# A change to a kernel

A Trainium2 kernel in Tile. Each change is traced through the code before it is run; then its result is given, and at the end why.

## The inputs

The reference program's inputs, by name, type and shape:

~~~text
x: float32 [16, 1024, 64]
adj: int32 [1024, 1024]
L0_gnn_W: float32 [64, 64]
L0_gnn_a: float32 [128, 1]
L1_gnn_w0: float32 [1, 1]
L1_gnn_b0: float32 [1]
L1_gnn_wa: float32 [64]
L1_gnn_ba: float32 [64]
L2_gnn_W: float32 [64, 64]
L2_gnn_a: float32 [128, 1]
L3_gnn_Wh: float32 [4, 64, 64]
L3_gnn_bh: float32 [4, 64]
L3_gnn_Wo: float32 [64, 256]
L3_gnn_bo: float32 [64]
L3_gnn_gamma: float32 [64]
L3_gnn_beta: float32 [64]
~~~

## The kernel

This version passes the check below.

~~~python
from contextlib import ExitStack
import concourse.bass as bass
import concourse.tile as tile
from concourse import bass_isa, mybir
from concourse.masks import make_identity
from concourse._compat import with_exitstack
F32 = mybir.dt.float32
BF16 = mybir.dt.bfloat16
F32R = mybir.dt.float32r
I32 = mybir.dt.int32
AF = mybir.ActivationFunctionType
ALU = mybir.AluOpType
AX = mybir.AxisListType
P = 128
FLT_MAX = 3.4028234e38
LN_EPS = 1e-5
ALPHA = 0.2
INV_SQRT2 = 0.7071067811865476
HEADROOM = 60.0
BIG = 2.0**53
PLAG = 3
@with_exitstack
def kernel_body(
    ctx: ExitStack,
    tc: tile.TileContext,
    x: bass.AP,
    adj: bass.AP,
    L0_W: bass.AP,
    L0_a: bass.AP,
    L1_w0: bass.AP,
    L1_b0: bass.AP,
    L1_wa: bass.AP,
    L1_ba: bass.AP,
    L2_W: bass.AP,
    L2_a: bass.AP,
    L3_Wh: bass.AP,
    L3_bh: bass.AP,
    L3_Wo: bass.AP,
    L3_bo: bass.AP,
    L3_gamma: bass.AP,
    L3_beta: bass.AP,
    out: bass.AP,
):
    nc = tc.nc
    B, N, D = x.shape
    C = N // P
    H = L3_Wh.shape[0]
    HD = H * D
    NP = HD // P
    GB = 4
    NG = B // GB
    HALF = N // 2
    CH = C // 2
    const = ctx.enter_context(tc.tile_pool(name="const", bufs=1))
    small = ctx.enter_context(tc.tile_pool(name="small", bufs=4))
    dram = ctx.enter_context(tc.tile_pool(name="rows", bufs=4, space=bass.MemoryType.DRAM))
    PSUM = bass.MemoryType.PSUM
    early = ExitStack()
    xpool = early.enter_context(tc.tile_pool(name="x", bufs=1))
    xg = []
    for g in range(NG):
        t = xpool.tile([P, C, GB, D], F32, tag=f"x{g}", name=f"x{g}")
        xg.append(t)
    def xb(b):
        return xg[b // GB][:, :, b % GB, :]
    def load_x(b):
        nc.scalar.dma_start(xb(b), x[b].rearrange("(p c) d -> p c d", c=C))
    ident = const.tile([P, P], F32, tag="ident", name="ident")
    make_identity(nc, ident)
    identb = const.tile([P, P], BF16, tag="identb", name="identb")
    nc.vector.tensor_copy(identb, ident)
    identr = const.tile([P, P], F32R, tag="identr", name="identr")
    nc.vector.tensor_copy(identr, ident)
    ones = const.tile([P, P], F32, tag="ones", name="ones")
    nc.vector.memset(ones, 1.0)
    ones2 = const.tile([2, P], F32R, tag="ones2", name="ones2")
    nc.vector.tensor_copy(ones2, ones[:2])
    neg_half = {}
    for n in ((C,), (C, 2)):
        t = const.tile([P, *n], F32, tag=f"neg_half{len(n)}", name=f"neg_half{len(n)}")
        nc.vector.memset(t, -0.5)
        neg_half[n] = t
    headroom = const.tile([P, 1], F32, tag="headroom", name="headroom")
    nc.vector.memset(headroom, HEADROOM)
    def row_bc(ap, n, name):
        t = const.tile([P, n], F32, tag=name, name=name)
        nc.scalar.dma_start(t, ap.partition_broadcast(P))
        return t
    def bc_last(ap, n):
        return ap.unsqueeze(2).to_broadcast([P, ap.shape[1], n])
    def bc_mid(ap, n):
        return ap.unsqueeze(1).to_broadcast([P, n, ap.shape[1]])
    def normalized(y, dst, n, sq):
        def bc(t):
            return t.unsqueeze(len(n) + 1).to_broadcast([P, *n, D])
        st = small.tile([P, *n], F32, tag="ln_sum", name="ln_sum")
        nc.vector.tensor_reduce(st, y, AX.X, ALU.add)
        mean = small.tile([P, *n], F32, tag="ln_mean", name="ln_mean")
        nc.vector.tensor_scalar(mean, st, 1.0 / D, None, ALU.mult)
        nc.gpsimd.tensor_tensor(y, y, bc(mean), ALU.subtract)
        nc.scalar.activation(sq, y, AF.Square)
        vs = small.tile([P, *n], F32, tag="ln_vs", name="ln_vs")
        nc.vector.tensor_reduce(vs, sq, AX.X, ALU.add)
        ve = small.tile([P, *n], F32, tag="ln_ve", name="ln_ve")
        nc.vector.tensor_scalar(ve, vs, 1.0 / D, LN_EPS, ALU.mult, ALU.add)
        rstd = small.tile([P, *n], F32, tag="ln_rstd", name="ln_rstd")
        nc.gpsimd.tensor_tensor(rstd, ve, neg_half[n], ALU.pow)
        nc.gpsimd.tensor_tensor(dst, y, bc(rstd), ALU.mult)
    def leaky(dst, v):
        nc.vector.scalar_tensor_tensor(dst, v, ALPHA, v, ALU.mult, ALU.max)
    masks = [const.tile([P, N], BF16, tag=f"mask{c}", name=f"mask{c}") for c in range(C)]
    empty = const.tile([P, C], F32, tag="empty", name="empty")
    cap = const.tile([P, C], F32, tag="cap", name="cap")
    def pair_features(pool, ps, p):
        pt = ps.tile([P, N], F32, tag="o", name=f"pxT_{p}")
        for c in range(C):
            xs = xg[2 * p // GB][:, c, 2 * p % GB : 2 * p % GB + 2, :].rearrange("p b d -> p (b d)")
            nc.tensor.transpose(pt[:, c * P : (c + 1) * P], xs, ident)
        xT = pool.tile([P, N], F32, tag="xT", name=f"xT_{p}")
        nc.scalar.copy(xT, pt)
        return xT
    E = D + 3
    def gat_weights(pool, ps, W, a, name):
        w = pool.tile([P, 2, E], F32, tag="w", name=f"{name}_w", bufs=1)
        nc.vector.memset(w, 0.0)
        w2 = pool.tile([P, 2, P], F32, tag="w2", name=f"{name}_w2", bufs=1)
        nc.vector.memset(w2, 0.0)
        a_sb = pool.tile([D, 2], F32, tag="a", name=f"{name}_a", bufs=1)
        nc.scalar.dma_start(a_sb, a.rearrange("(t o) u -> o (t u)", o=D))
        wT = pool.tile([D, 2, D], F32, tag="wT", name=f"{name}_wT", bufs=1)
        for i in range(2):
            nc.scalar.dma_start(w[i * D : (i + 1) * D, i, :D], W)
        pt = ps.tile([P, HALF], F32, tag="m", name=f"{name}_pt")
        nc.tensor.transpose(pt[:D, :D], w[:D, 0, :D], ident[:D, :D])
        for i in range(2):
            nc.vector.tensor_copy(wT[:, i, :], pt[:D, :D])
        pa = ps.tile([P, HALF], F32, tag="m", name=f"{name}_pa")
        nc.tensor.matmul(pa[:, :2], wT.rearrange("p i d -> p (i d)"), a_sb, start=True, stop=True)
        wa = pool.tile([P, 2], F32, tag="wa", name=f"{name}_wa", bufs=1)
        nc.vector.tensor_copy(wa, pa[:, :2])
        for i in range(2):
            rows = slice(i * D, (i + 1) * D)
            nc.vector.tensor_copy(w[rows, i, D + 1 :], wa[rows])
            nc.vector.tensor_scalar(w2[rows, i, :], ones[rows, :], wa[rows, 1:2], None, ALU.mult)
        return w, w2
    def gat_layer(pool, ps, W, a, MT, name, to=None):
        w, w2 = gat_weights(pool, ps, W, a, name)
        junk = pool.tile([P, N], BF16, tag="junk", name=f"{name}_junk", bufs=1)
        pairs, st = {}, {}
        def prepare(p):
            xT = pair_features(pool, ps, p)
            hw = pool.tile([P, C, 2, E], F32, tag="hw", name=f"hw_{name}_{p}", bufs=3)
            for c0 in range(0, C, 3):
                n = min(3, C - c0)
                ph = ps.tile([P, HALF], F32, tag="m", name="ph")
                for j in range(n):
                    nc.tensor.matmul(
                        ph[:, j * 2 * E : (j + 1) * 2 * E], xT[:, (c0 + j) * P : (c0 + j + 1) * P],
                        w.rearrange("p i e -> p (i e)"), start=True, stop=True,
                    )
                nc.scalar.copy(
                    hw[:, c0 : c0 + n].rearrange("p c i e -> p (c i e)"), ph[:, : n * 2 * E]
                )
            nc.gpsimd.memset(hw[:, :, :, D : D + 1], 1.0)
            s2s = small.tile([P, C, 2], F32, tag="s2s", name=f"s2s_{name}_{p}")
            nc.vector.tensor_scalar(s2s, hw[:, :, :, D + 2], ALPHA, None, ALU.mult)
            pairs[p] = (xT, hw, s2s)
        def s2_rows(b):
            xT = pairs[b // 2][0]
            pk = ps.tile([P, N], F32, tag="s2", name=f"s2_{name}_{b}")
            for h in range(2):
                cols = slice(h * HALF, (h + 1) * HALF)
                nc.tensor.matmul(pk[:, cols], w2[:, b % 2, :], xT[:, cols], start=True, stop=True)
            mx = small.tile([P, C], F32, tag="mx", name=f"mx_{name}_{b}")
            st[b] = dict(s2=pk, mx=mx)
        def top(b, ic):
            nc.vector.tensor_tensor_reduce(
                out=junk, in0=st[b]["s2"], in1=masks[ic], scale=1.0, scalar=-FLT_MAX,
                op0=ALU.add, op1=ALU.max, accum_out=st[b]["mx"][:, ic : ic + 1],
            )
        def shifts(b):
            s1 = pairs[b // 2][1][:, :, b % 2, D + 1]
            m = small.tile([P, C], F32, tag="m", name="m")
            nc.vector.tensor_tensor(m, s1, st[b]["mx"], ALU.add)
            leaky(m, m)
            nc.vector.tensor_tensor(m, m, cap, ALU.min)
            u = small.tile([P, C], F32, tag="u", name="u")
            nc.vector.tensor_tensor(u, s1, m, ALU.subtract)
            cat = small.tile([P, 3, C], F32, tag="cat", name="cat")
            nc.vector.tensor_copy(cat[:, 0, :].bitcast(F32R), u)
            nc.vector.tensor_tensor(cat[:, 1, :], u, cat[:, 0, :], ALU.subtract)
            nc.vector.scalar_tensor_tensor(cat[:, 2, :], s1, ALPHA, m, ALU.mult, ALU.subtract)
            pt = ps.tile([P, HALF], F32, tag="m", name="pcat")
            nc.tensor.transpose(pt[: 3 * C, :P], cat.rearrange("p t c -> p (t c)"), ident)
            ct = pool.tile([3 * C, P], F32, tag="ct", name="ct")
            nc.vector.tensor_copy(ct, pt[: 3 * C, :P])
            rows = dram.tile([3, N], F32, tag="rows", name=f"rows_{name}_{b}")
            nc.sync.dma_start(rows.rearrange("t (c q) -> (t c) q", q=P), ct)
            u2 = pool.tile([2, N], F32R, tag="u2", name="u2")
            nc.sync.dma_start(u2.bitcast(F32), rows[:2])
            v = pool.tile([P, N], F32, tag="v", name="v")
            nc.sync.dma_start(v, rows[2].partition_broadcast(P))
            st[b].update(u2=u2, v=v)
        def u_rows(b):
            pu = ps.tile([P, N], F32, tag="u", name=f"u_{name}_{b}")
            for h in range(2):
                cols = slice(h * HALF, (h + 1) * HALF)
                nc.tensor.matmul(pu[:, cols], ones2, st[b]["u2"][:, cols], start=True, stop=True)
            st[b]["u"] = pu
        def tile_exp(b, k):
            _, hw, s2s = pairs[b // 2]
            i = b % 2
            q = pool.tile([P, N], F32, tag="q", name="q", bufs=3)
            nc.scalar.activation(q, st[b]["v"], AF.Identity, bias=s2s[:, k, i : i + 1])
            e = pool.tile([P, N], F32, tag="e", name="e", bufs=5)
            nc.vector.scalar_tensor_tensor(
                e, st[b]["u"], hw[:, k, i, D + 2 : D + 3], q, ALU.add, ALU.max
            )
            nc.gpsimd.tensor_tensor(e, e, MT[:, k, :], ALU.add)
            nc.scalar.activation(e, e, AF.Exp)
            return e
        def product(b, k, e):
            hw = pairs[b // 2][1]
            if k == 0:
                st[b]["o"] = ps.tile([P, N], F32, tag="o", name=f"o_{name}_{b}")
            for h in range(2):
                cols = slice(h * HALF, (h + 1) * HALF)
                nc.tensor.matmul(
                    st[b]["o"][: D + 1, cols], hw[:, k, b % 2, : D + 1], e[:, cols],
                    start=(k == 0), stop=(k == C - 1),
                )
        def finish(b):
            o = st.pop(b)["o"]
            oT = pool.tile([D + 1, N], F32, tag="oT", name="oT")
            nc.scalar.copy(oT, o[: D + 1, :])
            v = pool.tile([P, C, D], F32, tag="y", name="y")
            for h in range(2):
                pb_ = ps.tile([P, HALF], F32, tag="m", name="pb")
                pb = pb_[:, : CH * (D + 1)].rearrange("p (c d) -> p c d", d=D + 1)
                for j in range(CH):
                    c = h * CH + j
                    nc.tensor.transpose(pb[:, j, :], oT[:, c * P : (c + 1) * P], ident[: D + 1, : D + 1])
                rt = small.tile([P, CH], F32, tag="rt", name="rt")
                nc.vector.reciprocal(rt, pb[:, :, D])
                nc.vector.tensor_tensor(v[:, h * CH : (h + 1) * CH], pb[:, :, :D], bc_last(rt, D), ALU.mult)
            m = pool.tile([P, C, D], F32, tag="z", name="z")
            nc.scalar.activation(m, v, AF.Exp)
            nc.vector.tensor_scalar(m, m, 1.0, -1.0, ALU.min, ALU.add)
            vf, mf = (t.rearrange("p c d -> p (c d)") for t in (v, m))
            nc.vector.scalar_tensor_tensor(vf, vf, 0.0, mf, ALU.max, ALU.add)
            nc.gpsimd.tensor_tensor(v, v, xb(b), ALU.add)
            normalized(v, xb(b), (C,), m)
            if to is not None:
                nc.sync.dma_start(to[b].rearrange("(p c) d -> p c d", c=C), xb(b))
        prepare(0)
        s2_rows(0)
        for ic in range(C):
            top(0, ic)
        shifts(0)
        s2_rows(1)
        for ic in range(C):
            top(1, ic)
        u_rows(0)
        prepare(1)
        for b in range(B):
            if b + 2 < B:
                s2_rows(b + 2)
            if b + 1 < B:
                shifts(b + 1)
            for k in range(C):
                e = tile_exp(b, k)
                if b + 2 < B:
                    top(b + 2, k)
                product(b, k, e)
                if k == 0 and b > 0:
                    finish(b - 1)
                if k == 3 and b % 2 == 1 and b + 3 < B:
                    prepare((b + 3) // 2)
            if b + 1 < B:
                u_rows(b + 1)
        finish(B - 1)
    class PsGat:
        def __init__(self, stack):
            self.pool = stack.enter_context(tc.tile_pool(name="psg", bufs=1, space=PSUM))
        def tile(self, shape, dtype, tag, name):
            return self.pool.tile(shape, dtype, tag=tag, name=name, bufs=2 if tag == "m" else 1)
    mt_pool = early.enter_context(tc.tile_pool(name="mt", bufs=1))
    MT = mt_pool.tile([P, C, N], BF16, tag="mt", name="mt")
    with ExitStack() as st0:
        psg = PsGat(st0)
        with tc.tile_pool(name="stage", bufs=3) as stage:
            adj_v = adj.rearrange("(p c) n -> c p n", c=C)
            for c in range(C):
                a_sb = stage.tile([P, N], I32, tag="adj", name=f"adj{c}")
                nc.sync.dma_start(a_sb, adj_v[c])
                if c < 2:
                    load_x(c)
                nc.vector.tensor_scalar(
                    masks[c].rearrange("p (k q) -> p k q", k=C),
                    a_sb.rearrange("p (q k) -> p k q", k=C), 0.0, -BIG, ALU.is_le, ALU.mult,
                )
                pt = psg.tile([P, C, P], BF16, tag="m", name="pmT")
                for k in range(C):
                    nc.tensor.transpose(pt[:, k, :], masks[c][:, k * P : (k + 1) * P], identb)
                nc.scalar.copy(MT[:, :, c * P : (c + 1) * P], pt)
                nc.vector.tensor_reduce(empty[:, c : c + 1], masks[c], AX.X, ALU.max)
            for b in range(2, B):
                load_x(b)
            nc.vector.tensor_scalar(cap, empty, 2.0, BIG, ALU.mult, ALU.add)
            nc.vector.tensor_scalar(empty, empty, -1.0 / BIG, None, ALU.mult)
        with tc.tile_pool(name="l0", bufs=2) as l0:
            gat_layer(l0, psg, L0_W, L0_a, MT, "l0")
    w0 = row_bc(L1_w0.rearrange("a b -> (a b)"), 1, "w0")
    b0 = row_bc(L1_b0, 1, "b0")
    wa = row_bc(L1_wa, D, "wa")
    ba = row_bc(L1_ba, D, "ba")
    c0 = const.tile([P, 1], F32, tag="c0", name="c0")
    nc.vector.tensor_scalar(c0, w0, INV_SQRT2, None, ALU.mult)
    LB = 2
    LD = LB * D
    with tc.tile_pool(name="l1", bufs=1) as l1, tc.tile_pool(name="ps1", bufs=4, space=PSUM) as ps1:
        gT = l1.tile([P, C, N], F32R, tag="gT", name="gT")
        for k in range(C):
            nc.vector.tensor_scalar(gT[:, k, :], MT[:, k, :], 0.0, None, ALU.is_equal)
        def channels(g):
            xs = xg[g * LB // GB][:, :, g * LB % GB : g * LB % GB + LB, :]
            z = l1.tile([P, C, LB, D], F32, tag="z", name=f"z{g}")
            nc.scalar.activation(z, xs, AF.Identity, scale=c0, bias=b0)
            zf = z.rearrange("p c b d -> p (c b d)")
            t = l1.tile([P, C * LD], F32, tag="t", name=f"t{g}")
            nc.scalar.activation(t, zf, AF.Abs)
            nc.scalar.activation(t, t, AF.Exp, scale=-1.0)
            u = l1.tile([P, C * LD], F32, tag="u", name=f"u{g}")
            nc.vector.tensor_scalar(u, t, 1.0, None, ALU.add)
            lu = l1.tile([P, C * LD], F32, tag="lu", name=f"lu{g}")
            nc.scalar.activation(lu, u, AF.Ln)
            nc.vector.scalar_tensor_tensor(t, u, -1.0, t, ALU.add, ALU.subtract)
            nc.gpsimd.tensor_tensor(lu, lu, t, ALU.subtract)
            feat = l1.tile([P, C, LB, D], F32, tag="feat", name=f"feat{g}")
            nc.vector.scalar_tensor_tensor(
                feat.rearrange("p c b d -> p (c b d)"), zf, 0.0, lu, ALU.max, ALU.add
            )
            s = u.rearrange("p (n d) -> p n d", d=D)
            nc.gpsimd.tensor_tensor(
                s, feat.rearrange("p c b d -> p (c b) d"), bc_mid(wa, C * LB), ALU.mult
            )
            nc.gpsimd.tensor_tensor(s, s, bc_mid(ba, C * LB), ALU.add)
            s = u.rearrange("p (c f) -> p c f", c=C)
            top = l1.tile([P, LD], F32, tag="top", name=f"top{g}", bufs=2)
            nc.vector.tensor_reduce(top, s.rearrange("p c f -> p f c"), AX.X, ALU.max)
            gtop = l1.tile([P, LD], F32, tag="gtop", name=f"gtop{g}", bufs=2)
            nc.gpsimd.partition_all_reduce(gtop, top, P, bass_isa.ReduceOp.max)
            nc.vector.tensor_tensor(s, s, bc_mid(gtop, C), ALU.subtract)
            ef = l1.tile([P, C, LB, 2, D], F32, tag="ef", name=f"ef{g}")
            nc.scalar.activation(
                ef[:, :, :, 1, :], u.rearrange("p (c b d) -> p c b d", c=C, b=LB), AF.Exp, bias=headroom
            )
            nc.gpsimd.tensor_tensor(ef[:, :, :, 0, :], ef[:, :, :, 1, :], feat, ALU.mult)
            hi = l1.tile([P, C, LB * 2 * D], F32R, tag="efh", name=f"efh{g}", bufs=2)
            lo = l1.tile([P, C, LB * 2 * D], F32R, tag="efl", name=f"efl{g}", bufs=2)
            eff = ef.rearrange("p c b t d -> p c (b t d)")
            nc.scalar.copy(hi, eff)
            nc.vector.tensor_tensor(lo, eff, hi, ALU.subtract)
            fl = l1.tile([P, LD], F32, tag="fl", name=f"fl{g}", bufs=2)
            nc.vector.tensor_reduce(fl, feat.rearrange("p c b d -> p (b d) c"), AX.X, ALU.add)
            pf = ps1.tile([P, HALF], F32, tag="acc", name=f"pf{g}")
            nc.tensor.matmul(pf[:, :LD], ones, fl, start=True, stop=True)
            fs = l1.tile([P, LB, 2, D], F32, tag="fs", name=f"fs{g}", bufs=2)
            nc.vector.memset(fs[:, :, 1, :], float(N))
            nc.vector.tensor_copy(fs[:, :, 0, :], pf[:, :LD].rearrange("p (b d) -> p b d", b=LB))
            return xs, hi, lo, fs
        def weighted(g, xs, hi, lo, fs):
            y = l1.tile([P, C, LB, D], F32, tag="y", name=f"y{g}", bufs=2)
            for ic in range(C):
                po = ps1.tile([P, HALF], F32, tag="acc", name=f"po{g}_{ic}")[:, : LB * 2 * D]
                for k in range(C):
                    for part in (hi, lo):
                        nc.tensor.matmul(
                            po, gT[:, k, ic * P : (ic + 1) * P], part[:, k, :],
                            start=(k == 0 and part is hi), stop=(k == C - 1 and part is lo),
                        )
                nd = l1.tile([P, LB, 2, D], F32, tag="nd", name="nd", bufs=2)
                nc.vector.scalar_tensor_tensor(
                    nd.rearrange("p b t d -> p (b t d)"), fs.rearrange("p b t d -> p (b t d)"),
                    empty[:, ic : ic + 1], po, ALU.mult, ALU.add,
                )
                r = l1.tile([P, LB, D], F32, tag="r", name="r", bufs=2)
                nc.vector.reciprocal(r, nd[:, :, 1, :])
                nc.gpsimd.tensor_tensor(r, nd[:, :, 0, :], r, ALU.mult)
                nc.gpsimd.tensor_tensor(y[:, ic], r, xs[:, ic], ALU.add)
            sq = l1.tile([P, C, LB, D], F32, tag="sq", name=f"sq{g}")
            normalized(y, xs, (C, LB), sq)
        ahead = channels(0)
        for g in range(B // LB):
            now, ahead = ahead, channels(g + 1) if g + 1 < B // LB else None
            weighted(g, *now)
    x3 = dram.tile([B, N, D], F32, tag="x3", name="x3", bufs=1)
    with ExitStack() as st2:
        psg = PsGat(st2)
        with tc.tile_pool(name="l2", bufs=2) as l2:
            gat_layer(l2, psg, L2_W, L2_a, MT, "l2", x3)
    early.close()
    ps_s = ctx.enter_context(tc.tile_pool(name="ps_s", bufs=2, space=PSUM))
    ps_t = ctx.enter_context(tc.tile_pool(name="ps_t", bufs=3, space=PSUM))
    ps_a = ctx.enter_context(tc.tile_pool(name="ps_a", bufs=1, space=PSUM))
    l3 = ctx.enter_context(tc.tile_pool(name="l3", bufs=2))
    ep = ctx.enter_context(tc.tile_pool(name="ep", bufs=2))
    wl = l3.tile([P, NP, 2, D], F32, tag="wl", name="wl", bufs=1)
    for t in range(2):
        nc.scalar.dma_start(
            wl[:, :, t, :], L3_Wh.rearrange("h d c -> (h d) c").rearrange("(n p) c -> p n c", p=P)
        )
    whs = const.tile([P, 2, HD], F32R, tag="whs", name="whs")
    for n in range(NP):
        pt = ps_t.tile([P, HALF], F32, tag="t", name="pwh")
        nc.tensor.transpose(pt[:, :P], wl[:, n].rearrange("p t d -> p (t d)"), ident)
        cols = slice(n * P, (n + 1) * P)
        nc.vector.tensor_copy(whs[:, 0, cols], pt[:, :P])
        nc.vector.tensor_tensor(whs[:, 1, cols], pt[:, :P], whs[:, 0, cols], ALU.subtract)
    wo = l3.tile([D, HD], F32, tag="wo", name="wo", bufs=1)
    nc.scalar.dma_start(wo, L3_Wo)
    woT = const.tile([P, NP, 2, D], F32, tag="woT", name="woT")
    for n in range(NP):
        pt = ps_t.tile([P, HALF], F32, tag="t", name="pwo")
        nc.tensor.transpose(pt[:, :D], wo[:, n * P : (n + 1) * P], ident[:D, :D])
        for t in range(2):
            nc.vector.tensor_copy(woT[:, n, t, :], pt[:, :D])
    bh = const.tile([P, NP], F32, tag="bh", name="bh")
    nc.scalar.dma_start(bh, L3_bh.rearrange("h d -> (h d)").rearrange("(n p) -> p n", p=P))
    bo = row_bc(L3_bo, D, "bo")
    gamma = row_bc(L3_gamma, D, "gamma")
    beta = row_bc(L3_beta, D, "beta")
    other = const.tile([P, P], BF16, tag="other", name="other")
    nc.vector.tensor_scalar(other, ident, -1.0, 1.0, ALU.mult, ALU.add)
    for c in range(C):
        block = masks[c][:, c * P : (c + 1) * P]
        nc.vector.tensor_tensor(block, block, other, ALU.mult)
    lower = const.tile([P, 1], F32, tag="lower", name="lower")
    nc.vector.memset(lower[:D], 0.0)
    nc.vector.memset(lower[D:], 1.0)
    class Group:
        def __init__(self, hls, lhs, vs, qs, done):
            self.total = small.tile([P, 2, CH], F32, tag="total", name="total")
            self.done = done
            self.left = 2
            self.oT = [None, None]
            self.jobs = [
                dict(hl=hls[i], lh=lhs[i], v=vs[i], q=qs[i], group=self, at=i) for i in range(2)
            ]
    def stacks(name):
        hl = l3.tile([P, N], F32R, tag="hl", name=f"hl_{name}", bufs=4)
        lh = l3.tile([P, N], F32R, tag="lh", name=f"lh_{name}", bufs=4)
        return hl, lh
    def move(dst, src):
        nc.sync.dma_start(dst.bitcast(F32), src.bitcast(F32))
    xTs, zTs = {}, {}
    def features(b):
        xr = l3.tile([P, C, D], F32, tag="xr", name=f"xr_{b}", bufs=1)
        xhl = l3.tile([P, C, 2, D], F32R, tag="xhl", name=f"xhl_{b}", bufs=1)
        xT = l3.tile([P, N], F32R, tag="xT", name=f"xT_{b}", bufs=1)
        v = l3.tile([P, C, H, 2, D], F32R, tag="hv", name=f"hv_{b}")
        zTs[b] = l3.tile([P, NP, N], F32, tag="zT", name=f"zT_{b}", bufs=1)
        xTs[b] = (xT, v)
        def load():
            nc.sync.dma_start(xr, x3[b].rearrange("(p c) d -> p c d", c=C))
            nc.scalar.copy(xhl[:, :, 0, :], xr)
            nc.gpsimd.tensor_tensor(xhl[:, :, 1, :], xr, xhl[:, :, 0, :], ALU.subtract)
        def turn(q):
            pt = ps_t.tile([P, CH, P], F32R, tag="t", name="pxT")
            for j in range(CH):
                nc.tensor.transpose(
                    pt[:, j, :], xhl[:, q * CH + j].rearrange("p t d -> p (t d)"), identr
                )
            nc.scalar.copy(xT[:, q * HALF : (q + 1) * HALF], pt.rearrange("p c q -> p (c q)"))
        def values(c):
            ph = ps_t.tile([P, 2, H, D], F32, tag="t", name="phv")
            for j in range(2):
                for t in range(2):
                    nc.tensor.matmul(
                        ph[:, j].rearrange("p h d -> p (h d)"), xT[:, (c + j) * P : (c + j + 1) * P],
                        whs[:, t, :], start=(t == 0), stop=(t == 1),
                    )
            hf = l3.tile([P, 2, H, D], F32, tag="hf", name="hf", bufs=1)
            nc.scalar.copy(v[:, c : c + 2, :, 0, :], ph)
            nc.scalar.copy(hf, ph)
            nc.gpsimd.tensor_tensor(
                v[:, c : c + 2, :, 1, :], hf, v[:, c : c + 2, :, 0, :], ALU.subtract
            )
        return [load] + [lambda q=q: turn(q) for q in range(2)] + [
            lambda c=c: values(c) for c in range(0, C, 2)
        ]
    def pair(unit, b, n):
        def project():
            xT, v = xTs[b]
            ph = ps_s.tile([P, N], F32, tag="s", name=f"phT_{b}_{n}")
            for t in range(2):
                for h in range(2):
                    cols = slice(h * HALF, (h + 1) * HALF)
                    nc.tensor.matmul(
                        ph[:, cols], whs[:, t, n * P : (n + 1) * P], xT[:, cols],
                        start=(t == 0), stop=(t == 1),
                    )
            hi = l3.tile([P, N], F32R, tag="hi", name=f"hi_{b}_{n}", bufs=1)
            lo = l3.tile([P, N], F32R, tag="lo", name=f"lo_{b}_{n}", bufs=1)
            nc.scalar.copy(hi, ph)
            nc.vector.tensor_tensor(lo, ph, hi, ALU.subtract)
            hls, lhs = [], []
            for i in range(2):
                rows = slice(i * D, (i + 1) * D)
                hl, lh = stacks(f"{b}_{n}_{i}")
                move(hl[:D], hi[rows])
                move(hl[D:], lo[rows])
                move(lh[:D], lo[rows])
                move(lh[D:], hi[rows])
                hls.append(hl)
                lhs.append(lh)
            vs = [lambda k, i=i: v[:, k, 2 * n + i].rearrange("p t d -> p (t d)") for i in range(2)]
            for q in range(2):
                unit.append(Group(hls, lhs, vs, (q, q), lambda g, q=q: heads_out(b, n, q, g)))
        return ([] if n else features(b)) + [project]
    def outer(unit, b):
        hold = {}
        def project():
            zT = zTs.pop(b)
            ph = ps_s.tile([P, N], F32, tag="s", name=f"ph2T_{b}")
            for h in range(2):
                cols = slice(h * HALF, (h + 1) * HALF)
                for n in range(NP):
                    nc.tensor.matmul(
                        ph[:, cols], woT[:, n].rearrange("p t d -> p (t d)"), zT[:, n, cols],
                        start=(n == 0), stop=(n == NP - 1),
                    )
            half = l3.tile([P, N], F32R, tag="hi", name=f"half_{b}", bufs=1)
            nc.scalar.activation(half, ph, AF.Identity, scale=lower)
            hl, lh = stacks(f"{b}_o")
            nc.vector.tensor_tensor(hl, ph, half, ALU.subtract)
            move(lh[:D], hl[D:])
            move(lh[D:], hl[:D])
            v = l3.tile([P, C, P], F32R, tag="ov", name=f"ov_{b}")
            hold["hl"], hold["v"] = hl, v
            unit.append(
                Group((hl, hl), (lh, lh), [lambda k: v[:, k, :]] * 2, (0, 1), lambda g: outer_out(b, g))
            )
        def values(q):
            pt = ps_t.tile([P, CH, P], F32R, tag="t", name="pv")
            for j in range(CH):
                k = q * CH + j
                nc.tensor.transpose(pt[:, j, :], hold["hl"][:, k * P : (k + 1) * P], identr)
            nc.scalar.copy(hold["v"][:, q * CH : (q + 1) * CH, :], pt)
        return [project] + [lambda q=q: values(q) for q in range(2)]
    def folded(g):
        a, b = g.oT
        other = ep.tile([P, HALF], F32, tag="swap", name="swap")
        nc.sync.dma_start(other[:D], a[D:])
        nc.sync.dma_start(other[D:], b[:D])
        o = ep.tile([P, HALF], F32, tag="fold", name="fold")
        nc.gpsimd.tensor_tensor(o[:D], a[:D], other[:D], ALU.add)
        nc.gpsimd.tensor_tensor(o[D:], b[D:], other[D:], ALU.add)
        rt = small.tile([P, 2, CH], F32, tag="rt", name="rt")
        nc.vector.reciprocal(rt, g.total)
        return o, rt
    def heads_out(b, n, q, g):
        o, rt = folded(g)
        pt = ps_t.tile([P, HALF], F32, tag="t", name="prt")
        nc.tensor.transpose(pt[: 2 * CH, :P], rt.rearrange("p i r -> p (i r)"), ident)
        rT = small.tile([2 * CH, P], F32, tag="rT", name="rT", bufs=2)
        nc.scalar.copy(rT, pt[: 2 * CH, :P])
        rows = dram.tile([2, HALF], F32, tag="rt", name=f"rt_{b}_{n}_{q}")
        nc.sync.dma_start(rows.rearrange("i (r q) -> (i r) q", q=P), rT)
        r = ep.tile([P, HALF], F32, tag="r", name="r")
        for i in range(2):
            nc.sync.dma_start(r[i * D : (i + 1) * D], rows[i].partition_broadcast(D))
        nc.gpsimd.tensor_tensor(o, o, r, ALU.mult)
        nc.scalar.activation(o, o, AF.Identity, bias=bh[:, n : n + 1])
        leaky(zTs[b][:, n, q * HALF : (q + 1) * HALF], o)
    def outer_out(b, g):
        o, rt = folded(g)
        pt = ps_t.tile([P, CH, 2, D], F32, tag="t", name="po")
        for r in range(CH):
            nc.tensor.transpose(
                pt[:, r].rearrange("p i d -> p (i d)"), o[:, r * P : (r + 1) * P], ident
            )
        xr = ep.tile([P, C, D], F32, tag="xl", name=f"xl_{b}", bufs=1)
        nc.sync.dma_start(xr, x3[b].rearrange("(p c) d -> p c d", c=C))
        v = ep.tile([P, C, D], F32, tag="v", name="v", bufs=1)
        for i in range(2):
            nc.vector.tensor_tensor(
                v[:, i * CH : (i + 1) * CH], pt[:, :, i, :], bc_last(rt[:, i, :], D), ALU.mult
            )
        nc.gpsimd.tensor_tensor(v, v, bc_mid(bo, C), ALU.add)
        leaky(v, v)
        m = ep.tile([P, C, D], F32, tag="m", name="m", bufs=1)
        res = ep.tile([P, C, D], F32, tag="res", name="res", bufs=1)
        normalized(v, m, (C,), res)
        nc.gpsimd.tensor_tensor(m, m, bc_mid(gamma, C), ALU.mult)
        nc.gpsimd.tensor_tensor(m, m, bc_mid(beta, C), ALU.add)
        nc.gpsimd.tensor_tensor(m, m, xr, ALU.add)
        normalized(m, res, (C,), v)
        nc.sync.dma_start(out[b].rearrange("(p c) d -> p c d", c=C), res)
    def scores(job, r):
        ic = job["q"] * CH + r
        hl, lh = job["hl"], job["lh"]
        s = ps_s.tile([P, N], F32, tag="s", name="s")
        for k, rhs in enumerate((hl, lh)):
            for h in range(2):
                cols = slice(h * HALF, (h + 1) * HALF)
                nc.tensor.matmul(
                    s[:, cols], hl[:, ic * P : (ic + 1) * P], rhs[:, cols],
                    start=(k == 0), stop=(k == 1),
                )
        e = l3.tile([P, N], F32, tag="e", name="e", bufs=2 * CH)
        low = small.tile([P, 1], F32, tag="low", name="low")
        nc.vector.tensor_tensor_reduce(
            out=e, in0=s, in1=masks[ic], scale=-1.0, scalar=FLT_MAX,
            op0=ALU.add, op1=ALU.min, accum_out=low,
        )
        nc.scalar.activation(
            e, e, AF.Exp, bias=low, scale=-1.0,
            accum_out=job["group"].total[:, job["at"], r : r + 1],
        )
        job.setdefault("e", []).append(e)
    def turned(job, k):
        pt = ps_t.tile([P, CH, P], F32, tag="t", name="pt")
        for r in range(CH):
            nc.tensor.transpose(pt[:, r, :], job["e"][r][:, k * P : (k + 1) * P], ident)
        pf = pt.rearrange("p r q -> p (r q)")
        hi = l3.tile([P, HALF], F32R, tag="ehi", name="ehi", bufs=PLAG + 2)
        lo = l3.tile([P, HALF], F32R, tag="elo", name="elo", bufs=PLAG + 2)
        nc.scalar.copy(hi, pf)
        nc.vector.tensor_tensor(lo, pf, hi, ALU.subtract)
        job["parts", k] = (hi, lo)
    def product(job, k):
        if k == 0:
            job["o"] = ps_a.tile([P, HALF], F32, tag="acc", name="o")
        hi, lo = job.pop(("parts", k))
        v = job["v"](k)
        nc.tensor.matmul(job["o"], v, hi, start=(k == 0), stop=False)
        nc.tensor.matmul(job["o"], v, lo, start=False, stop=(k == C - 1))
    def finish(job):
        g = job["group"]
        oT = ep.tile([P, HALF], F32, tag="oT", name="oT", bufs=3)
        nc.scalar.copy(oT, job["o"])
        g.oT[job["at"]] = oT
        g.left -= 1
        if not g.left:
            g.done(g)
    lag = []
    def late(step):
        lag.append(step)
        while len(lag) > PLAG:
            lag.pop(0)()
    def consume(job, r):
        for k in (2 * r, 2 * r + 1):
            turned(job, k)
            late(lambda k=k: product(job, k))
            if k == C - 1:
                late(lambda: finish(job))
    order = []
    for b in range(B):
        order.append(("pair", b, 0))
        if 0 < b < B - 1:
            order.append(("outer", b - 1))
        order.append(("pair", b, 1))
    order += [("outer", B - 2), ("outer", B - 1)]
    def preparation(what):
        unit = []
        steps = pair(unit, *what[1:]) if what[0] == "pair" else outer(unit, *what[1:])
        return unit, steps
    unit, steps = preparation(order[0])
    for step in steps:
        step()
    prev = None
    for at, what in enumerate(order):
        last = at + 1 == len(order)
        nxt, steps = ([], []) if last else preparation(order[at + 1])
        jobs = [job for g in unit for job in g.jobs]
        count = CH * len(jobs)
        first = max(count // 2, 6) if not last and order[at + 1][0] == "outer" else 0
        i, total = 0, len(steps)
        for job in jobs:
            for r in range(CH):
                scores(job, r)
                if prev is not None:
                    consume(prev, r)
                i += 1
                while steps and (total - len(steps)) * max(count - 2 - first, 1) < (i - first) * total:
                    steps.pop(0)()
            prev = job
        while steps:
            steps.pop(0)()
        unit = nxt
    for r in range(CH):
        consume(prev, r)
    while lag:
        lag.pop(0)()
_INS = [
    "x", "adj", "L0_gnn_W", "L0_gnn_a", "L1_gnn_w0", "L1_gnn_b0", "L1_gnn_wa", "L1_gnn_ba",
    "L2_gnn_W", "L2_gnn_a", "L3_gnn_Wh", "L3_gnn_bh", "L3_gnn_Wo", "L3_gnn_bo",
    "L3_gnn_gamma", "L3_gnn_beta",
]
_OUTS = [((16, 1024, 64), "float32")]
def kernel(**inputs):
    import numpy as _np
    import concourse.bacc as _bacc
    import concourse.tile as _tile
    from concourse import mybir as _mybir
    from concourse.bass_utils import run_bass_kernel_spmd as _run
    nc = _bacc.Bacc("TRN2", target_bir_lowering=False, num_devices=1)
    arrays, args = {}, []
    for name in _INS:
        a = _np.ascontiguousarray(inputs[name])
        arrays[f"in_{name}_dram"] = a
        args.append(nc.dram_tensor(f"in_{name}_dram", a.shape, _mybir.dt.from_np(a.dtype), kind="ExternalInput").ap())
    for i, (shape, dtype) in enumerate(_OUTS):
        dt = _mybir.dt.from_np(_np.dtype(dtype))
        args.append(nc.dram_tensor(f"out_{i}_dram", shape, dt, kind="ExternalOutput").ap())
    with _tile.TileContext(nc) as tc:
        kernel_body(tc, *args)
    r = _run(nc, [arrays], core_ids=[0])
    got = tuple(r.results[0][f"out_{i}_dram"] for i in range(len(_OUTS)))
    return got[0]
~~~

## The check

Each version is built for the chip and then run in the instruction-level simulator with its race detector on. The run must end, and the outputs must be finite and agree with the reference within bounds. A version can fail by a data race, a semaphore race, a deadlock, NaN or inf, wrong values, a read of memory that it has not written, or a refusal by the build. The simulator fills memory that was never written with NaN and refuses most reads of bytes that still belong to an earlier tile. Tile gives a tile its slot at its first write; tiles of one tag take their slots in the order in which the code first writes them, while other ready work may be reordered; a deadlock over slots is found when the kernel is built.

## Change 1, to the kernel above

~~~diff
--- before.py
+++ after.py
@@ -548,55 +548,105 @@
                 nc.tensor.transpose(pt[:, j, :], hold["hl"][:, k * P : (k + 1) * P], identr)
             nc.scalar.copy(hold["v"][:, q * CH : (q + 1) * CH, :], pt)
         return [project] + [lambda q=q: values(q) for q in range(2)]
-    def folded(g):
+    clock = [0]
+    chains = []
+    def tick():
+        clock[0] += 1
+        due = [c for c in chains if c[0] <= clock[0]]
+        chains[:] = [c for c in chains if c[0] > clock[0]]
+        for _, links in due:
+            links.pop(0)()
+            if links:
+                chains.append((clock[0] + 1, links))
+    def chain(links):
+        links.pop(0)()
+        chains.append((clock[0] + 1, links))
+    def folded(g, name):
         a, b = g.oT
         other = ep.tile([P, HALF], F32, tag="swap", name="swap")
-        nc.sync.dma_start(other[:D], a[D:])
-        nc.sync.dma_start(other[D:], b[:D])
         o = ep.tile([P, HALF], F32, tag="fold", name="fold")
-        nc.gpsimd.tensor_tensor(o[:D], a[:D], other[:D], ALU.add)
-        nc.gpsimd.tensor_tensor(o[D:], b[D:], other[D:], ALU.add)
         rt = small.tile([P, 2, CH], F32, tag="rt", name="rt")
-        nc.vector.reciprocal(rt, g.total)
-        return o, rt
+        def swap():
+            nc.sync.dma_start(other[:D], a[D:])
+            nc.sync.dma_start(other[D:], b[:D])
+            nc.vector.reciprocal(rt, g.total)
+        def add():
+            nc.gpsimd.tensor_tensor(o[:D], a[:D], other[:D], ALU.add)
+            nc.gpsimd.tensor_tensor(o[D:], b[D:], other[D:], ALU.add)
+        return o, rt, swap, add
     def heads_out(b, n, q, g):
-        o, rt = folded(g)
-        pt = ps_t.tile([P, HALF], F32, tag="t", name="prt")
-        nc.tensor.transpose(pt[: 2 * CH, :P], rt.rearrange("p i r -> p (i r)"), ident)
-        rT = small.tile([2 * CH, P], F32, tag="rT", name="rT", bufs=2)
-        nc.scalar.copy(rT, pt[: 2 * CH, :P])
-        rows = dram.tile([2, HALF], F32, tag="rt", name=f"rt_{b}_{n}_{q}")
-        nc.sync.dma_start(rows.rearrange("i (r q) -> (i r) q", q=P), rT)
+        o, rt, swap, add = folded(g, f"{b}_{n}_{q}")
         r = ep.tile([P, HALF], F32, tag="r", name="r")
-        for i in range(2):
-            nc.sync.dma_start(r[i * D : (i + 1) * D], rows[i].partition_broadcast(D))
-        nc.gpsimd.tensor_tensor(o, o, r, ALU.mult)
-        nc.scalar.activation(o, o, AF.Identity, bias=bh[:, n : n + 1])
-        leaky(zTs[b][:, n, q * HALF : (q + 1) * HALF], o)
+        def shares():
+            pt = ps_t.tile([P, HALF], F32, tag="t", name="prt")
+            nc.tensor.transpose(pt[: 2 * CH, :P], rt.rearrange("p i r -> p (i r)"), ident)
+            rT = small.tile([2 * CH, P], F32, tag="rT", name="rT", bufs=2)
+            nc.scalar.copy(rT, pt[: 2 * CH, :P])
+            rows = dram.tile([2, HALF], F32, tag="rt", name=f"rt_{b}_{n}_{q}")
+            nc.sync.dma_start(rows.rearrange("i (r q) -> (i r) q", q=P), rT)
+            for i in range(2):
+                nc.sync.dma_start(r[i * D : (i + 1) * D], rows[i].partition_broadcast(D))
+        def scale():
+            nc.gpsimd.tensor_tensor(o, o, r, ALU.mult)
+        def bias():
+            nc.scalar.activation(o, o, AF.Identity, bias=bh[:, n : n + 1])
+        def act():
+            leaky(zTs[b][:, n, q * HALF : (q + 1) * HALF], o)
+        def both():
+            add()
+            shares()
+        chain([swap, both, scale, bias, act])
+    def normalizing(y, dst, sq):
+        st = small.tile([P, C], F32, tag="ln_sum", name="ln_sum")
+        mean = small.tile([P, C], F32, tag="ln_mean", name="ln_mean")
+        vs = small.tile([P, C], F32, tag="ln_vs", name="ln_vs")
+        ve = small.tile([P, C], F32, tag="ln_ve", name="ln_ve")
+        rstd = small.tile([P, C], F32, tag="ln_rstd", name="ln_rstd")
+        def sums():
+            nc.vector.tensor_reduce(st, y, AX.X, ALU.add)
+            nc.vector.tensor_scalar(mean, st, 1.0 / D, None, ALU.mult)
+            nc.gpsimd.tensor_tensor(y, y, bc_last(mean, D), ALU.subtract)
+        def squares():
+            nc.scalar.activation(sq, y, AF.Square)
+        def variances():
+            nc.vector.tensor_reduce(vs, sq, AX.X, ALU.add)
+            nc.vector.tensor_scalar(ve, vs, 1.0 / D, LN_EPS, ALU.mult, ALU.add)
+            nc.gpsimd.tensor_tensor(rstd, ve, neg_half[(C,)], ALU.pow)
+            nc.gpsimd.tensor_tensor(dst, y, bc_last(rstd, D), ALU.mult)
+        return [sums, squares, variances]
     def outer_out(b, g):
-        o, rt = folded(g)
-        pt = ps_t.tile([P, CH, 2, D], F32, tag="t", name="po")
-        for r in range(CH):
-            nc.tensor.transpose(
-                pt[:, r].rearrange("p i d -> p (i d)"), o[:, r * P : (r + 1) * P], ident
-            )
+        while chains:
+            tick()
+        o, rt, swap, add = folded(g, f"{b}_o")
         xr = ep.tile([P, C, D], F32, tag="xl", name=f"xl_{b}", bufs=1)
-        nc.sync.dma_start(xr, x3[b].rearrange("(p c) d -> p c d", c=C))
         v = ep.tile([P, C, D], F32, tag="v", name="v", bufs=1)
-        for i in range(2):
-            nc.vector.tensor_tensor(
-                v[:, i * CH : (i + 1) * CH], pt[:, :, i, :], bc_last(rt[:, i, :], D), ALU.mult
-            )
-        nc.gpsimd.tensor_tensor(v, v, bc_mid(bo, C), ALU.add)
-        leaky(v, v)
         m = ep.tile([P, C, D], F32, tag="m", name="m", bufs=1)
         res = ep.tile([P, C, D], F32, tag="res", name="res", bufs=1)
-        normalized(v, m, (C,), res)
-        nc.gpsimd.tensor_tensor(m, m, bc_mid(gamma, C), ALU.mult)
-        nc.gpsimd.tensor_tensor(m, m, bc_mid(beta, C), ALU.add)
-        nc.gpsimd.tensor_tensor(m, m, xr, ALU.add)
-        normalized(m, res, (C,), v)
-        nc.sync.dma_start(out[b].rearrange("(p c) d -> p c d", c=C), res)
+        def turn():
+            pt = ps_t.tile([P, CH, 2, D], F32, tag="t", name="po")
+            for r in range(CH):
+                nc.tensor.transpose(
+                    pt[:, r].rearrange("p i d -> p (i d)"), o[:, r * P : (r + 1) * P], ident
+                )
+            nc.sync.dma_start(xr, x3[b].rearrange("(p c) d -> p c d", c=C))
+            for i in range(2):
+                nc.vector.tensor_tensor(
+                    v[:, i * CH : (i + 1) * CH], pt[:, :, i, :], bc_last(rt[:, i, :], D), ALU.mult
+                )
+            nc.gpsimd.tensor_tensor(v, v, bc_mid(bo, C), ALU.add)
+        def act():
+            leaky(v, v)
+        def affine():
+            nc.gpsimd.tensor_tensor(m, m, bc_mid(gamma, C), ALU.mult)
+            nc.gpsimd.tensor_tensor(m, m, bc_mid(beta, C), ALU.add)
+            nc.gpsimd.tensor_tensor(m, m, xr, ALU.add)
+        def store():
+            nc.sync.dma_start(out[b].rearrange("(p c) d -> p c d", c=C), res)
+        def wait():
+            pass
+        chain(
+            [swap, add, turn, act, *normalizing(v, m, res), affine, wait, *normalizing(m, res, v), store]
+        )
     def scores(job, r):
         ic = job["q"] * CH + r
         hl, lh = job["hl"], job["lh"]
@@ -675,17 +725,20 @@
         nxt, steps = ([], []) if last else preparation(order[at + 1])
         jobs = [job for g in unit for job in g.jobs]
         count = CH * len(jobs)
-        first = max(count // 2, 6) if not last and order[at + 1][0] == "outer" else 0
+        first = (count if what[0] == "outer" else count - 4) if not last and order[at + 1][0] == "outer" else 0
         i, total = 0, len(steps)
         for job in jobs:
             for r in range(CH):
                 scores(job, r)
                 if prev is not None:
                     consume(prev, r)
+                tick()
                 i += 1
                 while steps and (total - len(steps)) * max(count - 2 - first, 1) < (i - first) * total:
                     steps.pop(0)()
             prev = job
+        while chains and first == count:
+            tick()
         while steps:
             steps.pop(0)()
         unit = nxt
@@ -693,6 +746,8 @@
         consume(prev, r)
     while lag:
         lag.pop(0)()
+    while chains:
+        tick()
 _INS = [
     "x", "adj", "L0_gnn_W", "L0_gnn_a", "L1_gnn_w0", "L1_gnn_b0", "L1_gnn_wa", "L1_gnn_ba",
     "L2_gnn_W", "L2_gnn_a", "L3_gnn_Wh", "L3_gnn_bh", "L3_gnn_Wo", "L3_gnn_bo",
~~~

### Trace

1. The hunks, in order.
   - `folded(g)` becomes tiles plus closures `swap` and `add`. New lists `clock` and `chains`, with `tick` and `chain`. Tags `swap`, `fold` (ep, 2 slots) and `rt` (small, 4 slots).
   - `heads_out` becomes the links swap, both, scale, bias, act. Tags `t`, `rT`, `rt`, `r`; target `zTs[b]`.
   - `normalizing` returns three links on the `ln_*` tags.
   - `outer_out` drains `chains`, then starts a 13-link chain over `xl`, `v`, `m`, `res` (1 slot each).
   - The main loop changes `first`, calls `tick()` per slot, and drains when `first == count`. A final drain closes the kernel.

2. Mechanics of `tick`. `chain` runs link 0 and appends `(clock[0] + 1, links)`. The next `tick` raises the clock, takes what is due, runs one link and re-appends it at `clock[0] + 1`. The due list is a separate list, so appending during the loop is harmless. `chain` is reached only through `finish`, never inside a tick, so there is no re-entry. Each tick advances each chain by one link, and the final `while chains` leaves none unissued.

3. When does `finish` fall? PLAG is 3. After job j's last consume the lag holds product 6, product 7 and finish. The next job's consume r=0 adds two products and pops products 6 and 7; at r=1 the first append pops finish. A job scored in slots 4j..4j+3 is consumed one job later and finished at slot 4(j+2)+1. In a pair unit (4 jobs, count 16), group 0 ends at slot 13 and group 1 at slot 5 of the next unit.

4. When does `leaky(zTs[b]...)` issue? For finish at slot s: swap in s, both at s's own tick, scale s+1, bias s+2, act s+3. Group 0: slot 13, so act at slot 0 of the next unit. Group 1: slot 5 of the next unit, act at slot 8.

5. Can `zTs.pop(b)` in the outer `project` come before an act, giving a missing key or a read of unwritten zT? First trip: order is pair(0,0), pair(0,1), pair(1,0), outer(0). The last act of b=0 is at slot 8 of pair(1,0). There `first = 16 - 4 = 12`, total 3, and the test `done * 2 < (i - 12) * 3` first holds at i=13, in slot 12, after that slot's tick. Project and values(0) issue there, values(1) at i=14. The act is four slots earlier. Every middle b repeats this, with the act of heads(b,0,1) at slot 0 of pair(b,1), since the outer unit has 8 slots.

6. Last trips. outer(14) is prepared in pair(15,1): project at slot 12, while b=14's last act came at slot 8 of pair(15,0). outer(15) is prepared in unit outer(14): count 8, `first = 8`, and `0 < (i - 8) * 3` fails up to i=8, so no step runs in the loop. heads(15,1,1) finishes at slot 5: both 5, scale 6, bias 7, act remaining. `while chains and first == count` is met with 8 == 8 and runs it before the steps. Elsewhere `first` is 12 or 0 against count 16 or 8, so no unwanted drain occurs. The pop follows the write.

7. zT has one slot. Does a write of zT_b come ahead of the read of zT_(b-1)? For b from 1 to 14, project(b-1) issues at slot 12 of pair(b,0), and zT_b's first act at slot 0 of the following unit. For b=15 no outer unit lies between: act(15,0,0) issues at slot 0 of pair(15,1), project(14) at slot 12. The write is therefore held until a later-written read.

8. Does that hold become a cycle? The held acts are heads(15,0,0) and heads(15,0,1), the latter from slot 5. They keep two `fold` slots. The next heads, (15,1,0), begins at slot 13, after project(14) in the code. Project(14) needs zT_14 (complete), an `s` bank pair, `hi` (freed by pair(15,1)'s moves) and hl/lh slots (4, the oldest belonging to finished pair(15,0)). Their `oT` and `swap` tiles are freed by `add`, and `r` by scale; none of these needs zT_15. Scores and products likewise touch no zT. Other ready work may pass the held leaky, so project(14) runs and zT_15 is granted.

9. Pool pressure from interleaved chains. outer_out(b-1) finishes at slot 5 of pair(b,1); add at 5, turn at 6, after which its `fold` is free. heads(b,1,0) starts at 13. `oT` has 3 slots and add issues in the finishing slot's tick. `g.total` is still read inside `swap`, which runs inside `chain` at once. `rt` has 4 slots and is consumed within two ticks. `ln_*` tiles are created early, but slots are given at first write, so the second set's late writes keep code order.

10. outer_out's one-slot tiles `xl`, `v`, `m`, `res`: the chain of 13 links starting at slot 5 ends by slot 0 of the next pair unit. The next outer_out is farther away. At the end, outer_out(14) starts at slot 5 of outer(15); outer_out(15) comes after the loop and its opening `while chains: tick()` issues the store of 14 first. No new first write precedes an older tile's reads.

11. Who writes each moved read? `shares` reads `rt` from `swap`; `scale` reads `o` from `add` and both halves of `r` from the two DMAs; `turn` reads `o` and `rt`, and loads `xr` before `affine`. `normalizing(v, m, res)` then affine, then `normalizing(m, res, v)`, matches the old call order: `res` is squares first and final output last, `v` is reused for squares after its last read. `bc_last(mean, D)` has shape [128, 8, 64], the old broadcast.

12. Operands: GpSimd still touches only SBUF, as the Trainium skill's PSUM page demands; PSUM sources `pt` go to VectorE and ScalarE. Transposes into `t` are read within the same closure, so no `t` bank stays open across ticks. Lambdas over loop variables are unchanged, and the closures bind per call. No tile grows.

13. Forecast: the riskiest place is zT's single slot, with act deferred past units. It is closed by `first = count - 4` (slot 12 against act at slot 8), by the drain on `first == count`, and, for b=15, by project(14) needing nothing the held acts keep. A clean run is expected.

Verdict before the run: it passes the check (chance of passing: 88 in 100).

### Result

The version passed the check.

## Why change 1 passed

A near version deadlocked:

~~~text
DeadlockException: Deadlock detected!
Tile v_31526 (needed by I-31554, InstTensorTensor from kernel.py::631) is waiting for a slot of tag 'v' (without tag= or offset=, a tile's tag is its name) of pool 'ep' (bufs=1); all of that tag's slots are held by v_31321.
If the tiles on a line above must be live at the same time, raise bufs= for their tag or give some of them another tag.
  line 770, in kernel: with _tile.TileContext(nc) as tc:
~~~

From that version to this one:

~~~diff
--- before.py
+++ after.py
@@ -616,4 +616,6 @@
         return [sums, squares, variances]
     def outer_out(b, g):
+        while chains:
+            tick()
         o, rt, swap, add = folded(g, f"{b}_o")
         xr = ep.tile([P, C, D], F32, tag="xl", name=f"xl_{b}", bufs=1)
~~~

The weak place is the last pair of batches. `outer_out(14)` starts at slot 5 of unit outer(15), so swap and add issue in slot 5, turn in slot 6 and act in slot 7. No tick follows until `outer_out(15)`, which `finish` calls while the lag empties. There the opening `while chains:` / `tick()` issues the nine remaining links of batch 14, its store last, before batch 15 writes anything in the one-slot tags `xl`, `v`, `m`, `res`.

The near version lacks exactly those two lines, so the final drain would advance both chains together. Batch 15's `turn` then writes `v` in the second tick, while batch 14 uses its `v` again in the seventh and eighth, as `sq` of the second normalization. The message agrees: an `InstTensorTensor` waits for tag `v` of `ep` (bufs=1), held by an older `v`.

The rest of the cycle is likely this, as the message does not name it: batch 15's `ln_sum` is first written in the fourth tick, ahead of batch 14's second `ln_sum` in the sixth. First writes of a tag keep code order, and batch 15's needs its `v`. That rule comes from the check's description, the slot wait from the message. Tile found this while building, so no program reached a chip.

The trace in hindsight. Step 10 decided it: it names the one-slot tiles, places `outer_out(14)` at slot 5 of outer(15), and credits the opening drain with issuing the store of 14 first. The near run, with those lines missing, confirms that they are needed. Its slots recount correctly, as do the 13 links, slot 12 for `project`, and `first` of 8 against count 8. Step 13 puts the risk in zT's single slot, which the pass settles for the build; the near run shows that `v` in the last two batches is the place a missing drain breaks. Step 8 rests on the stated rule that ready work may be reordered; the pass bears it out.

To carry over. When straight-line code is split into links issued over later ticks, find where two chains using the same one-slot tags can be pending together, the end of the loop included, and check that a drain issues the older chain's last use before the newer chain's first write.
